# A change to a kernel

A Trainium2 kernel in raw Bass. Each change is traced through the code before it is run; then its result is given, and at the end why.

## The inputs

From the reference program:

~~~python
kernel_name = 'mk_xattn_seq_d2_seqx_r4_93c8c7'
~~~

The reference program's inputs, by name, type and shape:

~~~text
x: float32 [4, 512, 320]
ctx_768: float32 [4, 1601, 192]
L0_xattn_n1_g: float32 [320]
L0_xattn_n1_b: float32 [320]
L0_xattn_q1: float32 [320, 320]
L0_xattn_k1: float32 [320, 320]
L0_xattn_v1: float32 [320, 320]
L0_xattn_o1_w: float32 [320, 320]
L0_xattn_o1_b: float32 [320]
L0_xattn_n2_g: float32 [320]
L0_xattn_n2_b: float32 [320]
L0_xattn_q2: float32 [320, 320]
L0_xattn_k2: float32 [192, 320]
L0_xattn_v2: float32 [192, 320]
L0_xattn_o2_w: float32 [320, 320]
L0_xattn_o2_b: float32 [320]
L0_xattn_n3_g: float32 [320]
L0_xattn_n3_b: float32 [320]
L0_xattn_ff_w1: float32 [320, 2560]
L0_xattn_ff_b1: float32 [2560]
L0_xattn_ff_w2: float32 [1280, 320]
L0_xattn_ff_b2: float32 [320]
L1_xattn_n1_g: float32 [320]
L1_xattn_n1_b: float32 [320]
L1_xattn_q1: float32 [320, 320]
L1_xattn_k1: float32 [320, 320]
L1_xattn_v1: float32 [320, 320]
L1_xattn_o1_w: float32 [320, 320]
L1_xattn_o1_b: float32 [320]
L1_xattn_n2_g: float32 [320]
L1_xattn_n2_b: float32 [320]
L1_xattn_q2: float32 [320, 320]
L1_xattn_k2: float32 [192, 320]
L1_xattn_v2: float32 [192, 320]
L1_xattn_o2_w: float32 [320, 320]
L1_xattn_o2_b: float32 [320]
L1_xattn_n3_g: float32 [320]
L1_xattn_n3_b: float32 [320]
L1_xattn_ff_w1: float32 [320, 2560]
L1_xattn_ff_b1: float32 [2560]
L1_xattn_ff_w2: float32 [1280, 320]
L1_xattn_ff_b2: float32 [320]
~~~

## The kernel

This version passes the check below. Parts that the changes do not touch are left out, as marked.

~~~python
from contextlib import ExitStack
import concourse.bass as bass
from concourse import mybir
F32 = mybir.dt.float32
F32R = mybir.dt.float32r
ALU = mybir.AluOpType
ACT = mybir.ActivationFunctionType
AX_X = mybir.AxisListType.X
P = 128
B, T, D = 4, 512, 320
L = 2
J, C = 1601, 192
H, DH = 20, 16
F = 4 * D
EPS = 1e-5
HG = 4
G = H // HG
TT = T // P
KC = 3
DC = [(c * P, min(P, D - c * P)) for c in range(KC)]
CC = C // 2
JP = J + 1
JT = (J + P - 1) // P
JN = [(n, min(512, JP - n)) for n in range(0, JP, 512)]
FM = F // P
RING = 3
DRING = 4
QK_RING = 3
class Attn:
    def __init__(self, keys, key_rows, units, unit_at, stage, slot0, kt0, num0):
        self.keys = keys
        self.kt = len(key_rows)
        self.key_rows = key_rows
        self.units = units
        self.unit_at = unit_at
        self.mt_at = self.kt - 1
        self.stage = stage
        self.slots = 4 * self.kt + 2
        self.slot0, self.kt0, self.num0 = slot0, kt0, num0
    def turn_slot(self, g):
        if isinstance(g, int):
            return self.slot0 + (0 if g == 0 else g * self.slots - 1)
        return g * self.slots + (self.slot0 - 1)
    def bank_at(self, g):
        return g * (4 + 2 * len(self.units)) + (POS[self.stage] + 2 * len(self.units))
def spread(n, kt, first, last):
    at = [0] * kt
    for i in range(n):
        at[first + i * (last - first + 1) // n] += 1
    return at
HALF = 802
SELF_UNITS = [(h, (q, q + 1), 0, T) for h in range(HG) for q in range(0, TT, 2)]
CROSS_UNITS = [(h, (q,), n, min(HALF, JP - n)) for h in range(HG) for q in range(TT) for n in (0, HALF)]
SELF = Attn(T, [P] * TT, SELF_UNITS, spread(len(SELF_UNITS), TT, 1, 3), "max1", 0, 0, 0)
CROSS = Attn(JP, [min(P, J - k * P) for k in range(JT)], CROSS_UNITS, spread(len(CROSS_UNITS), JT, 2, 11),
             "max2", G * SELF.slots, G * SELF.kt, G)
SLOTS = G * (SELF.slots + CROSS.slots)
KTS = G * (SELF.kt + CROSS.kt)
GROUPS = 2 * G
KT_CREDIT = 2 + TT
assert SELF.slots % RING == 0 and CROSS.slots % RING == 0 and SELF.kt0 % 2 == 0 and CROSS.kt0 % 2 == 0
STAGES = [("t1", KC, 1, 0), ("q1", KC, 1, 0), ("k1", KC, 1, 0), ("v1", TT, 1, 3),
# ... lines 63 to 66 left out
POS, COUNT, WIDTH, SKIP = {}, {}, {}, {}
BANKS = 0
for _name, _n, _w, _skip in STAGES:
    POS[_name], COUNT[_name], WIDTH[_name], SKIP[_name] = BANKS, _n, _w, _skip
    BANKS += _n * _w + _skip
assert BANKS % DRING == 0 and all(POS[s] % DRING == 0 for s in ("max1", "max2", "ff1"))
def done(stage, i=None):
    return POS[stage] + (COUNT[stage] if i is None else i + 1) * WIDTH[stage]
def begin(stage, i):
    return POS[stage] + (i + 1) * WIDTH[stage]
def step(stage, i):
    return WIDTH[stage] + (SKIP[stage] if i == COUNT[stage] - 1 else 0)
KEY_JOBS = [(c, n, cols) for n, cols in JN for c in range(KC)]
ROW_JOBS = [(c, 0, T) for c in range(KC)]
QK0 = {"q1": 0, "k1": KC, "q2": 2 * KC, "k2": 3 * KC}
QK_TILES = 3 * KC + len(KEY_JOBS)
assert QK_TILES % QK_RING == 0
STACK = {"q": (0, 1, 0), "k": (0, 0, 1)}
K_ROWS = 3 * DH
Q_ROWS = 64
STAGE_DMAS = 4
STORE_DMAS = 3
SMALL = ["q1", "k1", "v1", "q2"]
def blocks_kernel(nc, x, ctx_in, w, out):
    es = ExitStack()
    with es:
        def sb(name, shape, dt=F32):
            return es.enter_context(nc.sbuf_tensor(name, shape, dt))
        def sem(name):
            return es.enter_context(nc.semaphore(name))
# ... lines 97 to 101 left out
        brow = sb("brow", [P, 3, D])
        gcol = sb("gcol", [P, 3, 2, KC])
        b1col = sb("b1col", [P, 2, FM])
        X = sb("X", [P, TT, D])
        HN = sb("HN", [P, TT, D])
        hT = sb("hT", [P, KC, T])
        stats = sb("stats", [P, TT, 6])
        mv = sb("mv", [P, TT, 2])
        rstd = sb("rstd", [P, 2, TT])
        CT = sb("CT", [P, JT, C])
        cT_OA = sb("cT_OA", [P, 2 * JP])
        cT = cT_OA[0:CC, :].rearrange("p (c n) -> p c n", c=2)
        OA = cT_OA[:, 0:(G + 1) * T].rearrange("p (g n) -> p g n", g=G + 1)
        V_uT = sb("V_uT", [P, FM * T])
        V = V_uT[:, 0:JT * D].rearrange("p (k n) -> p k n", k=JT)
        uT = V_uT[:, :].rearrange("p (m n) -> p m n", m=FM)
        KS = sb("KS", [P, 2, 2, JP], F32R)
        QS = sb("QS", [P, 2, HG, T], F32R)
        VS = sb("VS", [P, 2, JT, HG, 32])
        ET = sb("ET", [P, 2, HG, T])
        QK = ET[:, :, :, :].rearrange("p a h n -> p (a h) n")
        OU = sb("OU", [P, T])
        RD = sb("RD", [P, TT, HG])
        mx = sb("mx", [P, TT, HG, 2])
        nm = sb("nm", [P, TT, HG])
        MS = sb("MS", [P, TT, 2, 2, 2])
        MT = sb("MT", [2 * HG, T])
# ... lines 129 to 131 left out
        pd = [es.enter_context(nc.psum_tensor(f"pd{i}", [P, 2, 512], F32)) for i in range(DRING // 2)]
        pr = [es.enter_context(nc.psum_tensor(f"pr{i}", [P, 512], F32)) for i in range(RING)]
        po = es.enter_context(nc.psum_tensor("po", [P, 512], F32))
        def bank(pos):
            return pd[(pos % DRING) // 2][:, pos % 2, :]
        def split_tile(q, part, rows, cols):
            return QK[0:rows, 2 * (q % QK_RING) + part, 0:cols]
        scr = {k: nc.dram_tensor("scr_" + k, (H, Q_ROWS if k[0] == "q" else K_ROWS, JP if k == "k2" else T), F32,
# ... lines 140 to 145 left out
        x_in = sem("x_in")
        ctx_loaded = sem("ctx_loaded")
        wff1_in = [sem(f"wff1_in{i}") for i in range(2)]
        bank_ready = sem("bank_ready")
        bank_free = sem("bank_free")
        slot_ready = sem("slot_ready")
        slot_free = sem("slot_free")
        high_ready = sem("high_ready")
        stored = [sem(f"stored{i}") for i in range(QK_RING)]
        stats_done = sem("stats_done")
# ... lines 156 to 159 left out
        bias_done = sem("bias_done")
        staged = sem("staged")
        vals_staged = sem("vals_staged")
        keys_done = sem("keys_done")
# ... lines 164 to 167 left out
        x_stored = sem("x_stored")
        passed = sem("passed")
        block = es.enter_context(nc.Block())
        def alone(eng):
            eng.sem_inc(passed, 1)
        def pairs(eng, group):
            with eng.Fori(0, G // 2) as i:
                group(i * 2, 0)
                group(i * 2 + 1, 1)
            group(G - 1, 0)
        W_LOADS = 4 * KC + 2 * HG + 2 + 3 + 6 * KC + 2
# ... lines 179 to 181 left out
        CONSTS = 6
        @block.sync
        def _(sp):
            sp.dma_start(out.rearrange("b (s p) d -> (b s) (p d)", p=32),
                         x.rearrange("b (s p) d -> (b s) (p d)", p=32)).then_inc(x_copied, 16)
            for s in stored:
                sp.sem_inc(s, 16 * STORE_DMAS)
            sp.sem_inc(max_in, 32)
            sp.wait_ge(x_copied, 16)
            sp.wait_ge(consts, CONSTS)
            ones = CT[0:2, :, :].rearrange("p t c -> p (t c)")[:, 0:JP]
            for par in range(2):
                for pair in range(2):
                    for e in (0, 64):
                        sp.dma_start(KS[e + 3 * DH:e + 3 * DH + 2, par, pair, :].bitcast(F32), ones
                                     ).then_inc(ones_in, 16)
            sp.wait_ge(zeroed, len(cleared))
            for k in ("q1", "q2"):
                for h in (0, H // 2):
                    sp.dma_start(scr[k][h:h + H // 2, K_ROWS:Q_ROWS, :].rearrange("h r n -> r h n"),
                                 V_uT[0:Q_ROWS - K_ROWS, :].rearrange("p (h n) -> p h n", h=H // 2)
                                 ).then_inc(ones_in, 16)
            sp.wait_ge(ones_in, 16 * 12)
            with sp.Fori(0, L) as l:
                def load(dst, src):
                    sp.dma_start(dst, src).then_inc(w_in, 16)
                def layer(name):
                    a = w[name]
                    return a[bass.ds(l, 1)].rearrange(
                        "l " + " ".join("abc"[:len(a.shape) - 1]) + " -> (l a) " + " ".join("bc"[:len(a.shape) - 2]))
# ... lines 212 to 229 left out
                with sp.Fori(0, B) as b:
                    it = l * B + b
                    entry = out[bass.ds(b, 1)].rearrange("b (t p) d -> p (b t) d", p=P)
                    sp.dma_start(X[:, :, :], entry).then_inc(x_in, 16)
                    full = (JT - 1) * P
                    sp.dma_start(CT[:, 0:JT - 1, :], ctx_in[bass.ds(b, 1), 0:full, :].rearrange(
                        "b (t p) c -> p (b t) c", p=P)).then_inc(ctx_loaded, 16)
                    sp.dma_start(CT[0:J - full, JT - 1, :], ctx_in[bass.ds(b, 1), full:J, :].rearrange(
                        "b p c -> (b p) c")).then_inc(ctx_loaded, 16)
                    def store(kind, jobs):
                        for i, (c, n0, cols) in enumerate(jobs):
                            q, (r, m) = QK0[kind] + i, DC[c]
                            sp.wait_ge(bank_free, it * BANKS + DRING + done(kind, i))
                            for k, part in enumerate(STACK[kind[0]]):
                                sp.dma_start(scr[kind][r // DH:(r + m) // DH, k * DH:(k + 1) * DH, n0:n0 + cols],
                                             split_tile(q, part, m, cols)).then_inc(stored[q % QK_RING], 16)
                    def wait_stored(tiles):
                        for s in range(QK_RING):
                            n = (tiles - s + QK_RING - 1) // QK_RING
                            sp.wait_ge(stored[s], it * (16 * STORE_DMAS * QK_TILES // QK_RING) + 16 * STORE_DMAS * (1 + n))
                            alone(sp)
                    def attention(a, qs, ks):
                        def group(g, par):
                            sp.wait_ge(keys_done, it * KTS + g * a.kt + (KT_CREDIT + a.kt0 - a.kt))
                            for e in range(2):
                                sp.dma_start(KS[64 * e:64 * e + K_ROWS, par, :, 0:a.keys].bitcast(F32),
                                             ks[bass.ds(g * HG + e, HG // 2, 2), :, :].rearrange("h r n -> r h n")
                                             ).then_inc(staged, 16)
                                sp.dma_start(QS[64 * e:64 * e + Q_ROWS, par, e::2, :].bitcast(F32),
                                             qs[bass.ds(g * HG + e, HG // 2, 2), :, :].rearrange("h r n -> r h n")
                                             ).then_inc(staged, 16)
                            sp.wait_ge(slot_free, it * SLOTS + RING + 1 + a.turn_slot(g))
                            for e in range(2):
                                r = 64 * e + K_ROWS
                                sp.dma_start(QS[r:r + 2, par, e::2, :].bitcast(F32), MT[4 * e:4 * e + 4, :]
                                             ).then_inc(max_in, 16)
                        group(0, 0)
                        with sp.Fori(0, G // 2) as i:
                            group(i * 2 + 1, 1)
                            group(i * 2 + 2, 0)
# ... lines 270 to 273 left out
                    store("q2", ROW_JOBS)
                    store("k2", KEY_JOBS)
                    wait_stored(QK_TILES)
                    attention(CROSS, scr["q2"], scr["k2"])
                    with sp.Fori(0, FM // 2) as i:
                        for a in range(2):
                            m = i * 2 + a
                            sp.wait_ge(bank_ready, it * BANKS + m * 2 + (POS["ff1"] - 2))
                            for v in range(2):
                                for c, (r, rows) in enumerate(DC):
                                    sp.dma_start(wff1[0:rows, a, c, v, :],
                                                 w["ff_w1"][bass.ds(l, 1), r:r + rows, bass.ds(m * P + v * F, P)
                                                            ].rearrange("l p n -> (l p) n")).then_inc(wff1_in[a], 16)
                    sp.wait_ge(bank_free, it * BANKS + DRING + BANKS)
                    sp.dma_start(entry, X[:, :, :]).then_inc(x_stored, 16)
                    sp.wait_ge(x_stored, it * 16 + 16)
                    alone(sp)
        @block.gpsimd
        def _(pool):
            gp = nc.gpsimd
            for t in cleared:
                gp.memset(t, 0.0).then_inc(zeroed, 1)
            pool.sem_inc(vals_staged, 1)
            gp.memset(minus_half[:, :], -0.5).then_inc(consts, 1)
            gp.memset(OU[:, :], 1.0).then_inc(consts, 1)
            gp.memset(CT[:, :, :], 1.0).then_inc(consts, 1)
            pool.wait_ge(zeroed, len(cleared))
            gp.affine_select(out=ident[:, :], in_=ident[:, :], compare_op=ALU.not_equal, fill=1.0,
                             base=0, pattern=[[-1, P]], channel_multiplier=1).then_inc(consts, 1)
            of_head = sel[:, :].rearrange("p (a m) -> p a m", a=HG)
            gp.affine_select(out=of_head, in_=of_head, compare_op=ALU.not_equal, fill=1.0,
                             base=-DH, pattern=[[-32, HG], [0, 32]], channel_multiplier=1).then_inc(consts, 1)
            gp.memset(VS[:, :, :, :, DH:DH + 1], 1.0).then_inc(consts, 1)
            with pool.Fori(0, L) as l:
                pool.wait_ge(w_in, l * (16 * W_LOADS) + 16 * W_LOADS)
                alone(pool)
                with pool.Fori(0, B) as b:
                    it = l * B + b
                    def norm_scale(i):
                        pool.wait_ge(mean_done, it * (3 * TT) + TT * (i + 1))
                        alone(pool)
                        gp.tensor_scalar(rstd[:, 0, :], mv[:, :, 1], EPS, None, ALU.add).then_inc(var_done, 1)
                        pool.wait_ge(var_done, it * 3 + i + 1)
                        gp.tensor_tensor(rstd[:, 1, :], rstd[:, 0, :], minus_half[:, :], ALU.pow
                                         ).then_inc(rstd_done, 1)
                        pool.wait_ge(norm_done, it * (3 * TT) + TT * (i + 1))
                        for t in range(TT):
                            gp.tensor_tensor(X[:, t, :], X[:, t, :], brow[:, i, :], ALU.add).then_inc(bias_done, 1)
                    def attention(a, stage):
                        def stage_values(g, par):
                            pool.wait_ge(keys_done, it * KTS + g * a.kt + (KT_CREDIT + a.kt0 - a.kt))
                            alone(pool)
                            for k in range(0, a.kt, 4):
                                n = min(4, a.kt - k)
                                ins = gp.tensor_copy(VS[:, par, k:k + n, :, 0:DH],
                                                     V[:, k:k + n, bass.ds(g * (HG * DH), HG * DH)].rearrange(
                                                         "p k (h d) -> p k h d", h=HG))
                            ins.then_inc(vals_staged, 1)
                        pool.wait_ge(bank_free, it * BANKS + DRING + done(stage))
                        alone(pool)
                        pairs(pool, stage_values)
                    norm_scale(0)
                    attention(SELF, "v1")
                    norm_scale(1)
                    attention(CROSS, "v2")
                    norm_scale(2)
        @block.scalar
        def _(act):
            act.sem_inc(slot_free, RING)
            act.sem_inc(sums_out, 1)
            with act.Fori(0, L) as l:
                act.wait_ge(w_in, l * (16 * W_LOADS) + 16 * W_LOADS)
                with act.Fori(0, B) as b:
                    it = l * B + b
                    def high(kind, jobs, scale):
                        for i, (c, n0, cols) in enumerate(jobs):
                            q, m = QK0[kind] + i, DC[c][1]
                            act.wait_ge(bank_ready, it * BANKS + done(kind, i))
                            act.wait_ge(stored[q % QK_RING], it * (16 * STORE_DMAS * QK_TILES // QK_RING) + 16 * STORE_DMAS * (1 + q // QK_RING))
                            nc.scalar.activation(split_tile(q, 0, m, cols).bitcast(F32R),
                                                 bank(POS[kind] + i)[0:m, 0:cols], ACT.Copy, scale=scale
                                                 ).then_inc(high_ready, 1)
                    def attention(a):
                        def turn(g, r, slot, skip=0):
                            act.wait_ge(max_in, it * (32 * GROUPS) + g * 32 + 32 * (a.num0 + 1))
                            act.wait_ge(slot_ready, it * SLOTS + slot + 1)
                            nc.scalar.copy(MT[:, :], pr[r % RING][0:2 * HG, :]).then_inc(slot_free, 1 + skip)
                        def group(g, par, last=False):
                            r, slot = 1, g * a.slots + (a.slot0 + 1)
                            for k, m in enumerate(a.key_rows):
                                act.wait_ge(keys_done, it * KTS + g * a.kt + (a.kt0 + k + KT_CREDIT - 1))
                                for h in range(HG):
                                    act.wait_ge(slot_ready, it * SLOTS + slot + 1)
                                    skip = last and k == a.kt - 1 and h == HG - 1
                                    nc.scalar.activation(ET[0:m, (par * a.kt + k) % 2, h, :], pr[r % RING][0:m, :],
                                                         ACT.Exp).then_inc(slot_free, 2 if skip else 1)
                                    r, slot = r + 1, slot + 1
                                if k == a.mt_at and not last:
                                    turn(g + 1, r, slot, skip=1)
                            act.wait_ge(keys_done, it * KTS + g * a.kt + (a.kt0 + a.kt + KT_CREDIT))
                            act.wait_ge(bank_free, it * BANKS + (a.bank_at(g) + 4 + DRING))
                            nc.scalar.copy(OU[:, :], po[:, :]).then_inc(sums_out, 1)
                        turn(0, 0, a.slot0)
                        with act.Fori(0, G // 2) as i:
                            group(i * 2, 0)
                            group(i * 2 + 1, 1)
                        group(G - 1, 0, last=True)
                    high("q1", ROW_JOBS, DH ** -0.5)
                    high("k1", ROW_JOBS, 1.0)
                    attention(SELF)
                    high("q2", ROW_JOBS, DH ** -0.5)
                    high("k2", KEY_JOBS, 1.0)
                    attention(CROSS)
                    with act.Fori(0, FM // 2) as i:
                        for j in range(2):
                            m = i * 2 + j
                            act.wait_ge(bank_ready, it * BANKS + m * 2 + (POS["ff1"] + 1))
                            act.wait_ge(bank_free, it * BANKS + m * 2 + (POS["ff1"] + DRING - 2))
                            nc.scalar.activation(ET[:, 0, j, :], bank(2 * j), ACT.Gelu,
                                                 bias=b1col[:, 1, bass.ds(m, 1)]).then_inc(gate_done, 1)
        @block.vector
        def _(dve):
            v = nc.vector
            dve.sem_inc(bank_free, DRING)
            with dve.Fori(0, L) as l:
                dve.wait_ge(w_in, l * (16 * W_LOADS) + 16 * W_LOADS)
                alone(dve)
                with dve.Fori(0, B) as b:
                    it = l * B + b
                    def normalise(i):
                        for t in range(TT):
                            v.bn_stats(stats[:, t, :], X[:, t, :]).then_inc(stats_done, 1)
                        for t in range(TT):
                            dve.wait_ge(stats_done, it * (3 * TT) + TT * i + t + 1)
                            alone(dve)
                            v.bn_aggr(mv[:, t, :], stats[:, t, :]).then_inc(mean_done, 1)
                        dve.wait_ge(rstd_done, it * 3 + i + 1)
                        for t in range(TT):
                            v.tensor_scalar(HN[:, t, :], X[:, t, :], mv[:, t, 0:1], rstd[:, 1, t:t + 1],
                                            ALU.subtract, ALU.mult).then_inc(norm_done, 1)
                        stage = f"t{i + 1}"
                        for c, (r, m) in enumerate(DC):
                            dve.wait_ge(bank_ready, it * BANKS + done(stage, c))
                            v.tensor_scalar(hT[0:m, c, :], bank(POS[stage] + c)[0:m, :], gcol[0:m, i, 0, c:c + 1],
                                            gcol[0:m, i, 1, c:c + 1], ALU.mult, ALU.add
                                            ).then_inc(bank_free, step(stage, c))
                    def low(kind, jobs, scale):
                        for i, (c, n0, cols) in enumerate(jobs):
                            q, m = QK0[kind] + i, DC[c][1]
                            dve.wait_ge(high_ready, it * QK_TILES + q + 1)
                            v.scalar_tensor_tensor(split_tile(q, 1, m, cols), bank(POS[kind] + i)[0:m, 0:cols],
                                                   scale, split_tile(q, 0, m, cols), ALU.mult, ALU.subtract
                                                   ).then_inc(bank_free, step(kind, i))
                    def take_values(stage, rows, groups):
                        dve.wait_ge(vals_staged, it * GROUPS + groups + 1)
                        for k, m in enumerate(rows):
                            dve.wait_ge(bank_ready, it * BANKS + done(stage, k))
                            v.tensor_copy(V[0:m, k, :], bank(POS[stage] + k)[0:m, 0:D]
                                          ).then_inc(bank_free, step(stage, k))
                    def attention(a):
                        def maxima(g, at):
                            for u, (h, qts, n0, cols) in enumerate(a.units):
                                dve.wait_ge(bank_ready, it * BANKS + at + (2 * u + 2))
                                both = pd[u % 2]
                                if a is SELF:
                                    v.reduce_max(mx[:, qts[0]:qts[0] + 2, h, 0], both[:, :, 0:cols], AX_X
                                                 ).then_inc(bank_free, 2)
                                else:
                                    v.reduce_max(mx[:, qts[0], h, n0 // HALF:n0 // HALF + 1],
                                                 both[:, :, :].rearrange("p a n -> p (a n)")[:, 0:cols], AX_X
                                                 ).then_inc(bank_free, 2)
                            dve.wait_ge(bank_free, it * BANKS + at + (2 * len(a.units) + DRING))
                            by_parity = nm[:, :, :].rearrange("p t (b e) -> p t e b", e=2)
                            v.tensor_reduce(nm[:, :, :], mx[:, :, :, 0:1 if a is SELF else 2], AX_X, ALU.max,
                                            negate=True).then_inc(max_steps, 1)
                            dve.wait_ge(max_steps, it * (3 * GROUPS) + g * 3 + (3 * a.num0 + 1))
                            v.tensor_copy(MS[:, :, :, 0, :].bitcast(F32R), by_parity).then_inc(max_steps, 1)
                            dve.wait_ge(max_steps, it * (3 * GROUPS) + g * 3 + (3 * a.num0 + 2))
                            v.tensor_tensor(MS[:, :, :, 1, :], by_parity, MS[:, :, :, 0, :], ALU.subtract
                                            ).then_inc(max_steps, 1)
                        def divide(g, at):
                            dve.wait_ge(bank_ready, it * BANKS + at + 2)
                            v.reciprocal(RD[:, :, :].rearrange("p t h -> p (t h)"), pd[0][:, 0, 0:TT * HG]
                                         ).then_inc(bank_free, 2)
                            dve.wait_ge(bank_ready, it * BANKS + at + 4)
                            dst = OA[:, G, :] if g is G else OA[:, bass.ds(g, 1), :].rearrange("p g n -> p (g n)")
                            v.tensor_tensor(dst, pd[1][:, 0, :], OU[:, :], ALU.mult).then_inc(bank_free, 2)
                        maxima(0, POS[a.stage])
                        with dve.Fori(0, G - 1) as i:
                            divide(i, a.bank_at(i))
                            maxima(i + 1, a.bank_at(i) + 4)
                        divide(G - 1, a.bank_at(G - 1))
                        divide(G, a.bank_at(G - 1) + 4)
                    def add_to_x(stage, biases):
                        for t in range(TT):
                            dve.wait_ge(bias_done, it * (3 * TT) + TT * biases + t + 1)
                            dve.wait_ge(bank_ready, it * BANKS + done(stage, t))
                            v.tensor_tensor(X[:, t, :], bank(POS[stage] + t)[:, 0:D], X[:, t, :], ALU.add
                                            ).then_inc(bank_free, step(stage, t))
                        dve.wait_ge(bank_free, it * BANKS + DRING + done(stage))
                        alone(dve)
# ... lines 475 to 483 left out
                    for c in range(2):
                        for i, (n0, cols) in enumerate(JN):
                            j = c * len(JN) + i
                            dve.wait_ge(bank_ready, it * BANKS + done("tc", j))
                            if n0 + cols > J:
                                v.tensor_copy(cT[:, c, J:JP], bank(POS["tc"] + j)[0:CC, J - 1 - n0:J - n0])
# ... lines 490 to 497 left out
                    with dve.Fori(0, FM // 2) as i:
                        for j in range(2):
# ... lines 500 to 502 left out
                            v.scalar_tensor_tensor(uT[:, bass.ds(m, 1), :].rearrange("p m n -> p (m n)"),
                                                   bank(2 * j + 1), b1col[:, 0, bass.ds(m, 1)], ET[:, 0, j, :],
                                                   ALU.add, ALU.mult).then_inc(bank_free, 2)
                    add_to_x("ff2", 2)
        @block.tensor
        def _(pe):
            mm = nc.tensor.matmul
            pe.sem_inc(keys_done, KT_CREDIT)
            pe.wait_ge(zeroed, len(cleared))
            pe.wait_ge(consts, CONSTS)
            pe.wait_ge(ones_in, 16 * 12)
            with pe.Fori(0, L) as l:
                pe.wait_ge(w_in, l * (16 * W_LOADS) + 16 * W_LOADS)
                alone(pe)
                with pe.Fori(0, B) as b:
                    it = l * B + b
                    def turn_norm(i):
                        stage = f"t{i + 1}"
                        for c, (r, m) in enumerate(DC):
                            pe.wait_ge(bank_free, it * BANKS + begin(stage, c))
                            alone(pe)
                            for t in range(TT):
                                if c == 0:
                                    pe.wait_ge(norm_done, it * (3 * TT) + TT * i + t + 1)
                                ins = nc.tensor.transpose(bank(POS[stage] + c)[0:m, t * P:(t + 1) * P],
                                                          HN[:, t, r:r + m], ident[:, :])
                            ins.then_inc(bank_ready, step(stage, c))
                    def project(kind):
                        for c, (r, m) in enumerate(DC):
                            pe.wait_ge(bank_free, it * BANKS + begin(kind, c))
                            for k in range(KC):
                                ins = mm(bank(POS[kind] + c)[0:m, :], wsq[kind][:, k, r:r + m], hT[:, k, :],
                                         start=k == 0, stop=k == KC - 1)
                            ins.then_inc(bank_ready, step(kind, c))
                    def attention(a):
                        def unit(par, u, at):
                            h, qts, n0, cols = a.units[u]
                            pe.wait_ge(bank_free, it * BANKS + at + (2 * u + 2))
                            if a is SELF:
                                parts = [(q, j, 0, cols) for j, q in enumerate(qts)]
                            else:
                                parts = [(qts[0], 0, n0, 512), (qts[0], 1, n0 + 512, cols - 512)]
                            for q, j, n, width in parts:
                                ins = mm(pd[u % 2][:, j, 0:width], QS[:, par, h, q * P:(q + 1) * P],
                                         KS[:, par, h // 2, n:n + width], start=True, stop=True)
                            ins.then_inc(bank_ready, 2)
                        def turn_max(g, r, slot, skip=0):
                            pe.wait_ge(slot_free, it * SLOTS + slot + 1)
                            pe.wait_ge(max_steps, it * (3 * GROUPS) + g * 3 + 3 * (a.num0 + 1))
                            for q in range(TT):
                                ins = mm(pr[r % RING][0:2 * HG, q * P:(q + 1) * P],
                                         MS[:, q, :, :, :].rearrange("p e a b -> p (e a b)"), ident[:, :],
                                         start=True, stop=True)
                            ins.then_inc(slot_ready, 1 + skip)
                        def weigh(g, par, k):
                            m = a.key_rows[k]
                            for h in range(HG):
                                n = 4 * (k + 1)
                                if h == 0:
                                    pe.wait_ge(slot_free, it * SLOTS + g * a.slots + (a.slot0 + 1 + n + RING))
                                ins = mm(po[32 * h:32 * h + 32, :], VS[0:m, par, k, h, :],
                                         ET[0:m, (par * a.kt + k) % 2, h, :], start=k == 0, stop=k == a.kt - 1)
                            ins.then_inc(keys_done, 1)
                        def turn_divisors(g, at):
                            pe.wait_ge(sums_out, it * GROUPS + g + (a.num0 + 1))
                            pe.wait_ge(bank_free, it * BANKS + at + 2)
                            for q in range(TT):
                                ins = mm(pd[0][:, 0, q * HG:(q + 1) * HG], OU[:, q * P:(q + 1) * P], sel[:, ::32],
                                         start=True, stop=True)
                            ins.then_inc(bank_ready, 2)
                        def spread_reciprocals(at):
                            pe.wait_ge(bank_free, it * BANKS + at + (DRING + 2))
                            for q in range(TT):
                                for h in range(HG):
                                    ins = mm(pd[1][32 * h:32 * h + 32, 0, q * P:(q + 1) * P],
                                             RD[:, q, h:h + 1].to_broadcast([P, 32]), ident[:, :],
                                             start=True, stop=True)
                            ins.then_inc(bank_ready, 2)
                        def group(g, par, last=False):
                            r, slot, u = 1, g * a.slots + (a.slot0 + 1), 0
                            at = a.bank_at(g)
                            if not last:
                                nxt = g + 1
                            pe.wait_ge(max_in, it * (32 * GROUPS) + g * 32 + 32 * (a.num0 + 2))
                            for k, m in enumerate(a.key_rows):
                                for h in range(HG):
                                    pe.wait_ge(slot_free, it * SLOTS + slot + 1)
                                    skip = last and k == a.kt - 1 and h == HG - 1
                                    mm(pr[r % RING][0:m, :], KS[:, par, h // 2, k * P:k * P + m], QS[:, par, h, :],
                                       start=True, stop=True).then_inc(slot_ready, 2 if skip else 1)
                                    r, slot = r + 1, slot + 1
                                    if k == 0 and h == 2:
                                        turn_divisors(g, at)
                                if k == 1:
                                    spread_reciprocals(at)
                                if not last:
                                    if u == 0 and a.unit_at[k]:
                                        pe.wait_ge(staged, it * (16 * STAGE_DMAS * GROUPS) + nxt * (16 * STAGE_DMAS)
                                                   + 16 * STAGE_DMAS * (a.num0 + 1))
                                    for _ in range(a.unit_at[k]):
                                        unit(1 - par, u, at + 4)
                                        u += 1
                                if k == 1:
                                    pe.wait_ge(vals_staged, it * GROUPS + g + (a.num0 + 2))
                                if k:
                                    weigh(g, par, k - 1)
                                if k == a.mt_at and not last:
                                    turn_max(nxt, r, slot, skip=1)
                            weigh(g, par, a.kt - 1)
                            if last:
                                turn_divisors(G, at + 4)
                                spread_reciprocals(at + 4)
                        pe.wait_ge(staged, it * (16 * STAGE_DMAS * GROUPS) + 16 * STAGE_DMAS * (a.num0 + 1))
                        for u in range(len(a.units)):
                            unit(0, u, POS[a.stage])
# ... lines 618 to 622 left out
                    def project_out(kind):
                        pe.wait_ge(bank_free, it * BANKS + (DRING + POS[kind]))
                        for t in range(TT):
                            pe.wait_ge(bank_free, it * BANKS + begin(kind, t))
                            for g in range(G):
                                ins = mm(bank(POS[kind] + t)[:, 0:D], OA[:, g + 1, t * P:(t + 1) * P], wo[kind][:, g, :],
                                         start=g == 0, stop=g == G - 1)
                            ins.then_inc(bank_ready, step(kind, t))
                    turn_norm(0)
                    pe.wait_ge(bank_free, it * BANKS + (DRING + done("t1")))
                    project("q1")
                    project("k1")
                    for t in range(TT):
                        pe.wait_ge(bank_free, it * BANKS + begin("v1", t))
                        for k in range(KC):
                            ins = mm(bank(POS["v1"] + t)[:, 0:D], hT[:, k, t * P:(t + 1) * P], wsq["v1"][:, k, :],
                                     start=k == 0, stop=k == KC - 1)
                        ins.then_inc(bank_ready, step("v1", t))
                    attention(SELF)
                    project_out("o1")
# ... lines 643 to 691 left out
_W = ["n1_g", "n1_b", "q1", "k1", "v1", "o1_w", "o1_b", "n2_g", "n2_b", "q2", "k2", "v2", "o2_w", "o2_b",
      "n3_g", "n3_b", "ff_w1", "ff_b1", "ff_w2", "ff_b2"]
def kernel(**inputs):
# ... lines 695 to 703 left out
    aps = {name: nc.dram_tensor(name, a.shape, mybir.dt.from_np(a.dtype), kind="ExternalInput").ap()
           for name, a in arrays.items()}
    out = nc.dram_tensor("out_dram", (B, T, D), F32, kind="ExternalOutput").ap()
# ... lines 707 to 709 left out
~~~

## The check

Each version is built for the chip and then run in the instruction-level simulator with its race detector on. The run must end, and the outputs must be finite and agree with the reference within bounds. A version can fail by a data race, a semaphore race, a deadlock, NaN or inf, wrong values, a read of memory that it has not written, or a refusal by the build. The simulator fills memory that was never written with NaN and refuses most reads of bytes that still belong to an earlier tile. The race detector takes semaphore waits and drains, with what follows from them, as order. Queue order serves between TensorE's matmuls and transposes, except in the row-tile case below; on another engine it does not order a compute instruction's write after an earlier compute instruction's read, whatever the distance. It also counts as data races, when nothing orders them, two engines on one PSUM bank and 32-partition quadrant, reads included; two matmuls from different row tiles of one tiling mode into one bank and quadrant; and two Pool instructions in which different Q7 cores both read or both write the same 16 partitions, the cores being counted from each operand's start partition. A wait on an engine's compute instruction covers its earlier compute instructions. Most reads of SBUF or PSUM bytes last written under another tensor's name are refused, padding included.

## Change 1, to the kernel above

~~~diff
--- before.py
+++ after.py
@@ -27,20 +27,20 @@
 DRING = 4
 QK_RING = 3
 class Attn:
-    def __init__(self, keys, key_rows, units, unit_at, stage, slot0, kt0, num0):
+    def __init__(self, keys, key_rows, units, unit_at, mt_at, stage, slot0, kt0, num0):
         self.keys = keys
         self.kt = len(key_rows)
         self.key_rows = key_rows
         self.units = units
         self.unit_at = unit_at
-        self.mt_at = self.kt - 1
+        self.mt_at = mt_at
         self.stage = stage
         self.slots = 4 * self.kt + 2
         self.slot0, self.kt0, self.num0 = slot0, kt0, num0
     def turn_slot(self, g):
-        if isinstance(g, int):
-            return self.slot0 + (0 if g == 0 else g * self.slots - 1)
-        return g * self.slots + (self.slot0 - 1)
+        if isinstance(g, int) and g == 0:
+            return self.slot0
+        return g * self.slots + (self.slot0 + 1 - self.slots + 4 * (self.mt_at + 1))
     def bank_at(self, g):
         return g * (4 + 2 * len(self.units)) + (POS[self.stage] + 2 * len(self.units))
 def spread(n, kt, first, last):
@@ -51,8 +51,8 @@
 HALF = 802
 SELF_UNITS = [(h, (q, q + 1), 0, T) for h in range(HG) for q in range(0, TT, 2)]
 CROSS_UNITS = [(h, (q,), n, min(HALF, JP - n)) for h in range(HG) for q in range(TT) for n in (0, HALF)]
-SELF = Attn(T, [P] * TT, SELF_UNITS, spread(len(SELF_UNITS), TT, 1, 3), "max1", 0, 0, 0)
-CROSS = Attn(JP, [min(P, J - k * P) for k in range(JT)], CROSS_UNITS, spread(len(CROSS_UNITS), JT, 2, 11),
+SELF = Attn(T, [P] * TT, SELF_UNITS, [2, 3, 3, 0], 2, "max1", 0, 0, 0)
+CROSS = Attn(JP, [min(P, J - k * P) for k in range(JT)], CROSS_UNITS, spread(len(CROSS_UNITS), JT, 1, 10), 11,
              "max2", G * SELF.slots, G * SELF.kt, G)
 SLOTS = G * (SELF.slots + CROSS.slots)
 KTS = G * (SELF.kt + CROSS.kt)
@@ -70,6 +70,7 @@
     POS[_name], COUNT[_name], WIDTH[_name], SKIP[_name] = BANKS, _n, _w, _skip
     BANKS += _n * _w + _skip
 assert BANKS % DRING == 0 and all(POS[s] % DRING == 0 for s in ("max1", "max2", "ff1"))
+UNIT_PLACES = {0: (), 1: (3,), 2: (1, 4), 3: (0, 2, 4), 4: (0, 1, 3, 4)}
 def done(stage, i=None):
     return POS[stage] + (COUNT[stage] if i is None else i + 1) * WIDTH[stage]
 def begin(stage, i):
@@ -103,6 +104,7 @@
         gcol = sb("gcol", [P, 3, 2, KC])
         b1col = sb("b1col", [P, 2, FM])
         X = sb("X", [P, TT, D])
+        XN = sb("XN", [P, TT, D])
         HN = sb("HN", [P, TT, D])
         hT = sb("hT", [P, KC, T])
         stats = sb("stats", [P, TT, 6])
@@ -187,6 +189,7 @@
             for s in stored:
                 sp.sem_inc(s, 16 * STORE_DMAS)
             sp.sem_inc(max_in, 32)
+            sp.sem_inc(x_stored, 16)
             sp.wait_ge(x_copied, 16)
             sp.wait_ge(consts, CONSTS)
             ones = CT[0:2, :, :].rearrange("p t c -> p (t c)")[:, 0:JP]
@@ -202,6 +205,15 @@
                                  V_uT[0:Q_ROWS - K_ROWS, :].rearrange("p (h n) -> p h n", h=H // 2)
                                  ).then_inc(ones_in, 16)
             sp.wait_ge(ones_in, 16 * 12)
+            def load_entry(b):
+                full = (JT - 1) * P
+                sp.dma_start(XN[:, :, :], out[bass.ds(b, 1)].rearrange("b (t p) d -> p (b t) d", p=P)
+                             ).then_inc(x_in, 16)
+                sp.dma_start(CT[:, 0:JT - 1, :], ctx_in[bass.ds(b, 1), 0:full, :].rearrange(
+                    "b (t p) c -> p (b t) c", p=P)).then_inc(ctx_loaded, 16)
+                sp.dma_start(CT[0:J - full, JT - 1, :], ctx_in[bass.ds(b, 1), full:J, :].rearrange(
+                    "b p c -> (b p) c")).then_inc(ctx_loaded, 16)
+            load_entry(0)
             with sp.Fori(0, L) as l:
                 def load(dst, src):
                     sp.dma_start(dst, src).then_inc(w_in, 16)
@@ -230,12 +242,6 @@
                 with sp.Fori(0, B) as b:
                     it = l * B + b
                     entry = out[bass.ds(b, 1)].rearrange("b (t p) d -> p (b t) d", p=P)
-                    sp.dma_start(X[:, :, :], entry).then_inc(x_in, 16)
-                    full = (JT - 1) * P
-                    sp.dma_start(CT[:, 0:JT - 1, :], ctx_in[bass.ds(b, 1), 0:full, :].rearrange(
-                        "b (t p) c -> p (b t) c", p=P)).then_inc(ctx_loaded, 16)
-                    sp.dma_start(CT[0:J - full, JT - 1, :], ctx_in[bass.ds(b, 1), full:J, :].rearrange(
-                        "b p c -> (b p) c")).then_inc(ctx_loaded, 16)
                     def store(kind, jobs):
                         for i, (c, n0, cols) in enumerate(jobs):
                             q, (r, m) = QK0[kind] + i, DC[c]
@@ -250,7 +256,8 @@
                             alone(sp)
                     def attention(a, qs, ks):
                         def group(g, par):
-                            sp.wait_ge(keys_done, it * KTS + g * a.kt + (KT_CREDIT + a.kt0 - a.kt))
+                            if not (isinstance(g, int) and g == 0):
+                                sp.wait_ge(slot_ready, it * SLOTS + g * a.slots + (a.slot0 - a.slots + 1))
                             for e in range(2):
                                 sp.dma_start(KS[64 * e:64 * e + K_ROWS, par, :, 0:a.keys].bitcast(F32),
                                              ks[bass.ds(g * HG + e, HG // 2, 2), :, :].rearrange("h r n -> r h n")
@@ -274,6 +281,10 @@
                     store("q2", ROW_JOBS)
                     store("k2", KEY_JOBS)
                     wait_stored(QK_TILES)
+                    sp.wait_ge(bias_done, it * (3 * TT) + TT)
+                    sp.wait_ge(bank_free, it * BANKS + DRING + done("tc"))
+                    alone(sp)
+                    load_entry((b + 1) % B)
                     attention(CROSS, scr["q2"], scr["k2"])
                     with sp.Fori(0, FM // 2) as i:
                         for a in range(2):
@@ -286,7 +297,7 @@
                                                             ].rearrange("l p n -> (l p) n")).then_inc(wff1_in[a], 16)
                     sp.wait_ge(bank_free, it * BANKS + DRING + BANKS)
                     sp.dma_start(entry, X[:, :, :]).then_inc(x_stored, 16)
-                    sp.wait_ge(x_stored, it * 16 + 16)
+                    sp.wait_ge(x_stored, it * 16 + 32)
                     alone(sp)
         @block.gpsimd
         def _(pool):
@@ -317,8 +328,11 @@
                         gp.tensor_tensor(rstd[:, 1, :], rstd[:, 0, :], minus_half[:, :], ALU.pow
                                          ).then_inc(rstd_done, 1)
                         pool.wait_ge(norm_done, it * (3 * TT) + TT * (i + 1))
+                        if i == 0:
+                            pool.wait_ge(x_stored, it * 16 + 16)
                         for t in range(TT):
-                            gp.tensor_tensor(X[:, t, :], X[:, t, :], brow[:, i, :], ALU.add).then_inc(bias_done, 1)
+                            gp.tensor_tensor(X[:, t, :], (X if i else XN)[:, t, :], brow[:, i, :], ALU.add
+                                             ).then_inc(bias_done, 1)
                     def attention(a, stage):
                         def stage_values(g, par):
                             pool.wait_ge(keys_done, it * KTS + g * a.kt + (KT_CREDIT + a.kt0 - a.kt))
@@ -354,22 +368,23 @@
                                                  bank(POS[kind] + i)[0:m, 0:cols], ACT.Copy, scale=scale
                                                  ).then_inc(high_ready, 1)
                     def attention(a):
-                        def turn(g, r, slot, skip=0):
+                        def turn(g, r, slot):
                             act.wait_ge(max_in, it * (32 * GROUPS) + g * 32 + 32 * (a.num0 + 1))
-                            act.wait_ge(slot_ready, it * SLOTS + slot + 1)
-                            nc.scalar.copy(MT[:, :], pr[r % RING][0:2 * HG, :]).then_inc(slot_free, 1 + skip)
+                            act.wait_ge(slot_ready, it * SLOTS + slot + 2)
+                            nc.scalar.copy(MT[:, :], pr[r % RING][0:2 * HG, :]).then_inc(slot_free, 1)
                         def group(g, par, last=False):
                             r, slot = 1, g * a.slots + (a.slot0 + 1)
                             for k, m in enumerate(a.key_rows):
                                 act.wait_ge(keys_done, it * KTS + g * a.kt + (a.kt0 + k + KT_CREDIT - 1))
                                 for h in range(HG):
-                                    act.wait_ge(slot_ready, it * SLOTS + slot + 1)
-                                    skip = last and k == a.kt - 1 and h == HG - 1
+                                    act.wait_ge(slot_ready, it * SLOTS + slot + 2)
+                                    skip = k == a.kt - 1 and h == HG - 1
                                     nc.scalar.activation(ET[0:m, (par * a.kt + k) % 2, h, :], pr[r % RING][0:m, :],
                                                          ACT.Exp).then_inc(slot_free, 2 if skip else 1)
                                     r, slot = r + 1, slot + 1
                                 if k == a.mt_at and not last:
-                                    turn(g + 1, r, slot, skip=1)
+                                    turn(g + 1, r, slot)
+                                    r, slot = r + 1, slot + 1
                             act.wait_ge(keys_done, it * KTS + g * a.kt + (a.kt0 + a.kt + KT_CREDIT))
                             act.wait_ge(bank_free, it * BANKS + (a.bank_at(g) + 4 + DRING))
                             nc.scalar.copy(OU[:, :], po[:, :]).then_inc(sums_out, 1)
@@ -401,15 +416,16 @@
                 with dve.Fori(0, B) as b:
                     it = l * B + b
                     def normalise(i):
+                        src = X if i else XN
                         for t in range(TT):
-                            v.bn_stats(stats[:, t, :], X[:, t, :]).then_inc(stats_done, 1)
+                            v.bn_stats(stats[:, t, :], src[:, t, :]).then_inc(stats_done, 1)
                         for t in range(TT):
                             dve.wait_ge(stats_done, it * (3 * TT) + TT * i + t + 1)
                             alone(dve)
                             v.bn_aggr(mv[:, t, :], stats[:, t, :]).then_inc(mean_done, 1)
                         dve.wait_ge(rstd_done, it * 3 + i + 1)
                         for t in range(TT):
-                            v.tensor_scalar(HN[:, t, :], X[:, t, :], mv[:, t, 0:1], rstd[:, 1, t:t + 1],
+                            v.tensor_scalar(HN[:, t, :], src[:, t, :], mv[:, t, 0:1], rstd[:, 1, t:t + 1],
                                             ALU.subtract, ALU.mult).then_inc(norm_done, 1)
                         stage = f"t{i + 1}"
                         for c, (r, m) in enumerate(DC):
@@ -508,6 +524,7 @@
         def _(pe):
             mm = nc.tensor.matmul
             pe.sem_inc(keys_done, KT_CREDIT)
+            pe.sem_inc(slot_ready, 1)
             pe.wait_ge(zeroed, len(cleared))
             pe.wait_ge(consts, CONSTS)
             pe.wait_ge(ones_in, 16 * 12)
@@ -546,18 +563,18 @@
                                 ins = mm(pd[u % 2][:, j, 0:width], QS[:, par, h, q * P:(q + 1) * P],
                                          KS[:, par, h // 2, n:n + width], start=True, stop=True)
                             ins.then_inc(bank_ready, 2)
-                        def turn_max(g, r, slot, skip=0):
+                        def turn_max(g, r, slot):
                             pe.wait_ge(slot_free, it * SLOTS + slot + 1)
                             pe.wait_ge(max_steps, it * (3 * GROUPS) + g * 3 + 3 * (a.num0 + 1))
                             for q in range(TT):
                                 ins = mm(pr[r % RING][0:2 * HG, q * P:(q + 1) * P],
                                          MS[:, q, :, :, :].rearrange("p e a b -> p (e a b)"), ident[:, :],
                                          start=True, stop=True)
-                            ins.then_inc(slot_ready, 1 + skip)
-                        def weigh(g, par, k):
+                            ins.then_inc(slot_ready, 1)
+                        def weigh(g, par, k, last):
                             m = a.key_rows[k]
                             for h in range(HG):
-                                n = 4 * (k + 1)
+                                n = 4 * (k + 1) + (1 if k > a.mt_at and not last else 0)
                                 if h == 0:
                                     pe.wait_ge(slot_free, it * SLOTS + g * a.slots + (a.slot0 + 1 + n + RING))
                                 ins = mm(po[32 * h:32 * h + 32, :], VS[0:m, par, k, h, :],
@@ -581,34 +598,38 @@
                         def group(g, par, last=False):
                             r, slot, u = 1, g * a.slots + (a.slot0 + 1), 0
                             at = a.bank_at(g)
-                            if not last:
-                                nxt = g + 1
+                            nxt = g + 1
+                            def next_unit(k, place, u):
+                                places = (3, 4) if k == 0 else UNIT_PLACES[a.unit_at[k]]
+                                if last or place not in places[:a.unit_at[k]]:
+                                    return u
+                                if u == 0:
+                                    pe.wait_ge(staged, it * (16 * STAGE_DMAS * GROUPS) + nxt * (16 * STAGE_DMAS)
+                                               + 16 * STAGE_DMAS * (a.num0 + 1))
+                                unit(1 - par, u, at + 4)
+                                return u + 1
                             pe.wait_ge(max_in, it * (32 * GROUPS) + g * 32 + 32 * (a.num0 + 2))
                             for k, m in enumerate(a.key_rows):
                                 for h in range(HG):
                                     pe.wait_ge(slot_free, it * SLOTS + slot + 1)
-                                    skip = last and k == a.kt - 1 and h == HG - 1
+                                    skip = k == a.kt - 1 and h == HG - 1
                                     mm(pr[r % RING][0:m, :], KS[:, par, h // 2, k * P:k * P + m], QS[:, par, h, :],
                                        start=True, stop=True).then_inc(slot_ready, 2 if skip else 1)
                                     r, slot = r + 1, slot + 1
                                     if k == 0 and h == 2:
                                         turn_divisors(g, at)
-                                if k == 1:
-                                    spread_reciprocals(at)
-                                if not last:
-                                    if u == 0 and a.unit_at[k]:
-                                        pe.wait_ge(staged, it * (16 * STAGE_DMAS * GROUPS) + nxt * (16 * STAGE_DMAS)
-                                                   + 16 * STAGE_DMAS * (a.num0 + 1))
-                                    for _ in range(a.unit_at[k]):
-                                        unit(1 - par, u, at + 4)
-                                        u += 1
+                                    if k == 0 and h == 3:
+                                        spread_reciprocals(at)
+                                    u = next_unit(k, h, u)
                                 if k == 1:
                                     pe.wait_ge(vals_staged, it * GROUPS + g + (a.num0 + 2))
                                 if k:
-                                    weigh(g, par, k - 1)
+                                    weigh(g, par, k - 1, last)
+                                u = next_unit(k, 4, u)
                                 if k == a.mt_at and not last:
-                                    turn_max(nxt, r, slot, skip=1)
-                            weigh(g, par, a.kt - 1)
+                                    turn_max(nxt, r, slot)
+                                    r, slot = r + 1, slot + 1
+                            weigh(g, par, a.kt - 1, last)
                             if last:
                                 turn_divisors(G, at + 4)
                                 spread_reciprocals(at + 4)
~~~

### Trace

1. Hunks in order.
- `Attn` takes `mt_at`; `turn_slot` gets a new formula; SELF uses units `[2, 3, 3, 0]` and mt 2, CROSS `spread(..,1,10)` and mt 11.
- `UNIT_PLACES` is added, and so is a new SBUF tensor `XN` [P, 4, 320].
- SP: credit of 16 on `x_stored`; `load_entry` into XN and CT before the loop and before CROSS attention; the per-iteration loads go; the staging wait moves from `keys_done` to `slot_ready`; `x_stored` is awaited at +32.
- Pool: the first bias add reads XN and writes X after an `x_stored` wait.
- ACT: slot waits become +2; the turn sits inside the ring; the skip rides on the last exp.
- DVE: `normalise(0)` reads XN.
- PE: credit of 1 on `slot_ready`; `weigh` wait adjusted; units and `spread_reciprocals` interleaved.

2. Slot numbers, SELF (kt 4, slots 18). Turn 0 is slot 0. Group 0 has keys at 1..12, the turn at 13, keys at 14..17, and the last key adds 2 and so covers 18. Group 1 starts at `g * a.slots + (a.slot0 + 1)` = 19. Group 4 starts at 73, has keys 73..88 and no turn; its last key adds 2 (covering 89), and CROSS starts at slot0 = 90. CROSS (54 slots, group 0): turn 90, keys 91..138, turn 139, keys 140..143, skip 144, group 1 at 145 = 54 + 91. PE and ACT both use `skip = k == a.kt - 1 and h == HG - 1` and both advance `r, slot` after the turn. The counts agree.

3. Does the ring bank agree across the skip? 18 and 54 are multiples of 3, so slot 19 uses bank 1. PE waits for 20; credit 3 plus slots 0..16 freed is 20, and slot 16 held bank 1. Slot 20 waits for 21; slot 17 lifts the count from 20 to 22, and it held bank 2. Slot 21 uses bank 0, last held by slot 15. Slot 90 waits for 91, reached when slot 87 (bank 0) is freed. Safe.

4. ACT waits: `slot + 2` with the PE credit 1 equals the old `slot + 1`. The prologue turn of ACT also gets +2. PE's own prologue call lies in lines left out and is untouched by the diff.

5. `turn_slot(1)` for SELF: 18 + (0+1-18+12) = 13. SP waits for RING+1+13 = 17, which is 3 plus slots 0..13 freed: the MT copy is finished. CROSS: 54 + (90+1-54+48) = 139, as in step 2.

6. `weigh` must see four finished exps. SELF k=2: n=12, the count is 3+1+12 after slot 12. k=3: n=17, wait 21. Before the last exp the count is 3+17=20, after it 22. Last group k=3: n=16, relative count 15 before and 17 after. Every case blocks correctly.

7. SP staging of KS/QS without `keys_done`: who reads those buffers? Only the units and key matmuls; V weights are in VS, which Pool guards by its unchanged wait. For g=2 SELF the wait is 36-17=19. With the credit, `slot_ready` before group 0's last key is 1+17=18, and after it 20. So every read of parity 0 has completed. TensorE matmuls complete in program order, so the wait covers the earlier ones. For g=1 the wait is 1, and parity 1 was last read in a previous attention. At g=1 in CROSS it is 54+37=91, one credit plus all 90 SELF slots.

8. Group 0 now has no wait. Its parity 0 was last read by group 4 of the preceding attention. SP has passed `store("q2")` or, by the same scheme, the q1 stores, each behind `bank_free` of projections that PE issues after that attention. DVE or its predecessors had waited for PE there. Closed.

9. Maximum rows: staging writes zeros over QS rows 48..63, the units read them, then the MT DMA writes rows 48..49. The MT DMA follows the turn, which follows `max_steps`, which follows the units. Are all units done by then? SELF 2+3+3=8 by k=2, place 4, and `turn_max` comes after it. CROSS: `i*10//32` gives 3 or 4 units at k=1..10, 32 in all, before k=11. `UNIT_PLACES` has exactly 3 or 4 places for these; k=0 uses `(3, 4)[:2]` or an empty tuple.

10. Score-bank order. At k=0: h=2 divisors (at), h=3 `spread_reciprocals` (at+2), then unit 0 (at+4). Unit 0 waits for `bank_free` at+6, i.e. the reciprocal is done with pd[0]; unit 1 waits for at+8, i.e. the product has read pd[1]. The order matches DVE's `divide` then `maxima`. No inversion.

11. Can the earlier positions deadlock? Group g, h=2 waits for `sums_out`; ACT writes it after group g-1's final weigh, which PE has issued, and after divide(g-1). Key h=3 needs the h=0 exp, whose `keys_done` wait asks only for weighs already issued. Unit 0 of SELF waits for staging of g+1; SP issues that after g-1's last key and after g's MT DMA, neither of which needs the present group. At turn slot 13, ACT waits for `max_in` of the present group, which PE already awaited at the group's start. Slot 16 needs slot 13 copied; nothing circular.

12. po is restarted in weigh(0) at k=1, after the `sums_out` wait at k=0, so ACT's read is over. MS and nm: units for g+1 follow `turn_max(g)` on PE, so DVE's `bank_ready` waits still order the rewrites.

13. XN. First write: `load_entry(0)` after `x_copied` and `ones_in` waits, the latter also protecting CT's ones. Each refill waits for `bias_done` ≥ it*12+4; Pool's adds there came after `norm_done`, which follows DVE's XN reads. CT refill waits for `bank_free` past "tc", whose PE reads precede the evacuation. The stage order and the x_in/ctx_loaded waits are partly left out; one increment set per iteration remains, with one surplus load at the end. Other CT readers in the unseen lines are not guessed at.

14. DRAM: the prefetch at layer 0, b=3 reads out[0], stored three iterations earlier and awaited through `x_stored`. Layer 1's rewrite of out[0] comes after that load has been consumed. The final surplus prefetch reads out[0] while out[3] is stored: disjoint.

15. X. Pool's first write in iteration it waits for `x_stored` ≥ 16*it+16, i.e. the credit plus `it` stores, so the previous store DMA has read X. SP's +32 is the credit plus it+1 stores. Did the removed X load guard anything else? DVE can now start the next norm during the store. HN's readers precede the t3 `bank_ready`; hT's precede ff2; mv's Pool read precedes `rstd_done`. These close on DVE's own waits.

16. Legality: Pool reads XN and brow in SBUF, and DVE reads XN in SBUF. XN costs 5,120 bytes. Printed tensors come to about 145 KB; the weights are left out, so no exact total can be formed, though plausible shapes stay some 15 KB below 208 KiB. `(b + 1) % B` on a loop value depends on the builder and no line shows a refusal.

17. Weighing: no fault was found. The riskiest new accesses are the early KS/QS refill, closed by the `slot_ready` wait together with the double increment on the last key, and Pool's write of X, closed by `pool.wait_ge(x_stored, it * 16 + 16)`. The residual risk is in unseen lines and the modulo. The forecast is a pass.

Verdict before the run: it passes the check (chance of passing: 85 in 100).

### Result

The version failed with a semaphore race.

~~~text
SemaphoreRace: The program ends on core 0 but no engine of the core is ordered after these semaphore increments. Wait for each on core 0 before the program ends (a plain Pool drain also waits for Pool's own DMAs):
  semaphore $106 ctx_loaded: SP (I-457) (incremented it to 288)
~~~

## Trying a fix

The message says that no engine is ordered after the SP increment I-457, which raises `ctx_loaded` to 288, before the program ends. `load_entry` adds 32 there. Change 1 calls it once before the loops and once in each of the L * B = 8 iterations, so 9 * 32 = 288. The consumers, likely still on their old per-iteration counts in left-out lines, need only 256. The fault comes from the last `load_entry((b + 1) % B)`: its data has no reader and its completion no wait. The same call raises `x_in` to 9 * 16 = 144, also one load beyond eight consumers, though the message does not list it. The repair must wait for both final counts. After SP's outer loop each wait runs once, and the prefetch stays free to overlap inside the loops.

~~~diff
--- before.py
+++ after.py
@@ -300,4 +300,6 @@
                     sp.wait_ge(x_stored, it * 16 + 32)
                     alone(sp)
+            sp.wait_ge(x_in, 16 * (L * B + 1))
+            sp.wait_ge(ctx_loaded, 32 * (L * B + 1))
         @block.gpsimd
         def _(pool):
~~~

SP now ends only after `x_in` reaches 144 and `ctx_loaded` reaches 288, exactly what nine `load_entry` calls supply, so neither wait can block for ever. The waits follow every other SP instruction in its section, and no other engine's section waits for SP afterwards, so no cycle arises. No space or data order changes. What remains is a value error or another race that this message hid, perhaps through left-out lines; a pass is likely. Chance of passing: 88 in 100.

The patched version passed the check.

The pass confirms that waiting at the end of SP's program closes the reported race and that no further fault in the check lay behind it; the patched version was not run on a chip. The wait for `ctx_loaded` is real order, so it cures the fault and leaves the prefetch's overlap in place. The message names `ctx_loaded` alone, and neither wait was tested without the other, so the try's claim that the repair must wait for both final counts is not shown for `x_in`. The surplus ninth load stays. That consumers keep their old counts is a guess at left-out lines, marked as likely.

## Why change 1 failed

The rule comes from the message: at program end some engine must be ordered after every DMA's semaphore increment. Before the change the loads stood at the top of each iteration, so each set had an iteration that used it. SP's closing `sp.wait_ge(x_stored, it * 16 + 32)` concerns another semaphore.

Chip: the Trainium skill's DMA page says that only the full increment proves the data landed and that a DMA semaphore must be 0 at first use, so a late increment could matter. The load is issued before the last CROSS attention, so lateness is improbable.

The trace in hindsight. Step 13 went wrong. It wrote "one increment set per iteration remains, with one surplus load at the end" and went no further: it never asked which wait covers a load that nobody reads. The printed code showed nine calls, eight iterations and no SP line after the loops.

Step 14 met the same surplus prefetch, compared only its DRAM addresses ("disjoint") and did not ask about its completion. Step 17's forecast of a pass is therefore false, and so is its sentence that the residual risk is in unseen lines and the modulo.

The slot arithmetic of steps 2, 3, 5, 6 and 7 recounts correctly, and the patched version passed with it unchanged.

To carry over. When a load is moved into a prefetch for the next iteration, count its issues against its waits. If the last trip issues one that nobody consumes, look for a wait that orders some engine after that load's increment before the program ends.
